# A change to a kernel

A Trainium2 kernel in raw Bass for eight cores. Each change is traced through the code before it is run; then its result is given, and at the end why.

## The inputs

From the reference program:

~~~python
kernel_name = 'mk_decoder_preln_d1_seqx_r8_8c12b9'
~~~

The reference program's inputs, by name, type and shape, before any split over the cores:

~~~text
x: float32 [8, 128, 512]
ctx_4096: float32 [8, 128, 512]
mask_BxSxS2_bk0: bool [8, 128, 128]
L0_attn_Wq: float32 [512, 512]
L0_attn_Wk: float32 [128, 512]
L0_attn_Wv: float32 [128, 512]
L0_attn_Wo: float32 [512, 512]
L0_xattn_position_bias: float32 [32, 128, 128]
L0_xattn_ln_weight: float32 [512]
L0_xattn_w_q: float32 [4096, 512]
L0_xattn_w_k: float32 [4096, 512]
L0_xattn_w_v: float32 [4096, 512]
L0_xattn_w_out: float32 [512, 4096]
L0_ffn_weight: float32 [512, 512]
L0_ffn_bias: float32 [512]
L0_ffn_lora_A: float32 [3, 16, 512]
L0_ffn_lora_B: float32 [3, 512, 16]
L0_ffn_lora_start_indices: int32 [4]
~~~

## The kernel

This version passes the check below. Parts that the changes do not touch are left out, as marked.

~~~python
from contextlib import ExitStack
import concourse.bass as bass
from concourse import mybir
F32 = mybir.dt.float32
F32R = mybir.dt.float32r
U8 = mybir.dt.uint8
I32 = mybir.dt.int32
ALU = mybir.AluOpType
ACT = mybir.ActivationFunctionType
AX = mybir.AxisListType
CORES = 8
P = 128
D = 512
EC = D // P
EPS = 1e-5
# ... lines 16 to 24 stand in the diff
WCOLS = EC * D
RANK = 48
LOW = 64
# ... lines 28 to 37 stand in the diff
C_SINQ, C_COSK, C_SINK = C_COSQ + SD, C_COSQ + 2 * SD, C_COSQ + 3 * SD
NCONST = C_COSQ + 4 * SD
def build(nc, x, ctxt, loads, posbias, mask, lnw, ffn, ffn_bias, lora, starts, consts, out):
    with ExitStack() as ctx:
        def sb(name, shape, dt=F32, scope=ctx):
            return scope.enter_context(nc.sbuf_tensor(name, shape, dt))
        def sem(name):
# ... lines 45 to 52 stand in the diff
        ident, causal = cst[:, C_IDENT:C_IDENT + P], cst[:, C_CAUSAL:C_CAUSAL + P]
        cT = sb("cT", [P, D])
        cTH, cTL = sb("cTH", [P, D], F32R), sb("cTL", [P, D], F32R)
# ... lines 56 to 58 left out
        xTH, xTL = sb("xTH", [P, D], F32R), sb("xTL", [P, D], F32R)
        xT = sb("xT", [P, D])
# ... lines 61 to 71 stand in the diff
        shift = sb("shift", [P, 1])
        rms, mhalf = sb("rms", [P, 1]), sb("mhalf", [P, 1])
        lnw_b, bias_b = sb("lnw_b", [P, D]), sb("bias_b", [P, D])
        mask8 = sb("mask8", [P, P], U8)
        madd, valid = sb("madd", [P, P]), sb("valid", [P, 1])
        lora_in = sb("lora_in", [LROWS, 2 * D + 2])
        la, lb, rowc = lora_in[:, 0:D], lora_in[:, D:2 * D], lora_in[:, 2 * D:2 * D + 2]
# ... lines 79 to 95 stand in the diff
        QT = [sb(f"QT{i}", [P, D], scope=ca) for i in range(2)]
        cP = [sb(f"cP{i}", [P, D], scope=ca) for i in range(2)]
# ... lines 98 to 102 left out
        s_ring = [[sem(f"ring_loaded{i}_half{h}") for h in range(2)] for i in range(RING)]
        s_x, s_const, s_ctx, s_small, s_lora = (sem(n) for n in (
            "x_loaded", "consts_loaded", "ctx_loaded", "small_loaded", "lora_loaded"))
        s_lnw, s_bias, s_mask, s_ffn = (sem(n) for n in ("lnw_loaded", "bias_loaded", "mask_loaded", "ffn_loaded"))
# ... lines 107 to 113 stand in the diff
        half_set, ms_step, rms_ready = sem("half_set"), sem("mean_square"), sem("rms_ready")
        xn_done, x_t = sem("x_normalised"), sem("x_transposed")
# ... lines 116 to 133 stand in the diff
        ones_set, w_sum, f_sum, shift_done, f_shift = (sem(n) for n in (
            "ones_set", "weff_summed", "ffn_column_sums", "shift", "ffn_shifted"))
        def at_least(eng, s, n):
            if n > 0:
                eng.wait_ge(s, n)
        def slot(w):
            i = LOADS.index(w)
            return ring[i % RING], s_ring[i % RING], 16 * (i // RING + 1)
        def blocks(ap, n=GH):
# ... lines 143 to 155 stand in the diff
                    for i in range(n)]
        def cols(heads):
            return slice(heads[0] * P, (heads[-1] + 1) * P)
        def wait_high(eng, w, h):
            eng.wait_ge(w_hi, 2 * SPLITS.index(w) + h + 1)
        def wait_low(eng, w, h):
            n = 2 * SPLITS.index(w) + h + 1
            eng.wait_ge(w_lo_dve, n)
            eng.wait_ge(w_lo_pool, n)
# ... lines 165 to 167 left out
        def chunk(t, e, n=D):
            return t[:, e * n:(e + 1) * n]
        def width(kind):
            return 2 * SKV * SD if kind == "SKV" else D
        def low(eng, e_, w, e, done):
# ... lines 173 to 175 left out
            e_.tensor_tensor(chunk(WL[j % SETS], e, n), chunk(r, e, n), chunk(WH[j % SETS], e, n).bitcast(F32), ALU.subtract)\
              .then_inc(done, 1)
# ... lines 178 to 216 stand in the diff
                sp.dma_start(out[:, c], acc[:, c]).then_inc(s_out, 16)
            sp.wait_ge(s_out, 2 * 16)
        @block.tensor
        def _(pe):
            mm = nc.tensor.matmul
            def transposes(src, dst, n, done):
# ... lines 223 to 244 stand in the diff
                for e in range(EC):
                    if e % 2 == 0:
                        pe.wait_ge(s[e // 2], loaded)
# ... lines 248 to 250 left out
                i.then_inc(done, 1)
            def project(kind, g):
                n = PROJ.index((kind, g))
                if n >= 2:
                    k, h = PROJ[n - 2]
                    if k == "V":
                        pe.wait_ge(v_out, h + 1)
# ... lines 258 to 363 stand in the diff
                    i = mm(bS[g % 2][:, c], QT[g % 2][:, c], KT[:, k], start=True, stop=True)
# ... lines 365 to 372 stand in the diff
                        c = slice(h * P, (h + 1) * P)
                        i = nc.tensor.transpose(b[:, c], cP[g % 2][:, c], ident)
                    i.then_inc(c_t, 1)
            def c_values(g):
                if g == 0:
                    pe.wait_ge(v_out, GROUPS)
# ... lines 379 to 389 left out
            def c_output(g, half):
                H, L = split_of(("O", g))
                heads = range(2 * half, 2 * half + 2)
                n = [n for n, part, *_b in parts(g) if heads[0] in part][0]
# ... lines 394 to 400 stand in the diff
                for h in heads:
                    mm(bOUT[:], chunk(OTL[g % 2], h, P), chunk(H, h), start=False, stop=False)
                wait_low(pe, ("O", g), half)
# ... lines 404 to 409 left out
            for g in range(GROUPS - 2):
# ... lines 411 to 416 left out
                if g:
# ... lines 418 to 423 stand in the diff
            c_output(last - 3, 0)
# ... lines 425 to 443 left out
            for i in range(2):
# ... lines 445 to 454 left out
                pe.wait_ge(weff_lo, EC)
# ... lines 456 to 459 left out
        def _(act):
# ... lines 461 to 482 stand in the diff
                if kind == "Q":
                    at_least(act, c_s, g - 1)
                dst = KT[:, g * D:(g + 1) * D] if kind == "K" else QT[g % 2][:]
# ... lines 486 to 540 stand in the diff
                act.wait_ge(c_max, g + 1)
                for h in range(GH):
                    c = cP[g % 2][:, h * P:(h + 1) * P]
                    i = nc.scalar.activation(c, c, ACT.Exp, bias=cmax[g % 2][:, h:h + 1],
                                             accum_out=csum[g % 2][:, h:h + 1])
                i.then_inc(c_exp, 1)
            def c_out_hi(g):
                at_least(act, c_out, g - 1)
                for n, heads, _t, b in parts(g):
                    act.wait_ge(c_pv, n)
                    copy(OTH[g % 2][:, cols(heads)], b[:, cols(heads)]).then_inc(c_ohi, 1)
# ... lines 552 to 557 stand in the diff
                if g:
# ... lines 559 to 568 left out
            act.wait_ge(weff_done, EC)
# ... lines 570 to 576 stand in the diff
        @block.vector
        def _(dve):
            v = nc.vector
# ... lines 580 to 590 left out
            def values_out(g):
                dve.wait_ge(proj_done, PROJ.index(("V", g)) + 1)
                v.tensor_copy(V[:, g * D:(g + 1) * D], bP[1][:]).then_inc(v_out, 1)
# ... lines 594 to 706 stand in the diff
            stats(1, acc)
# ... lines 708 to 710 left out
            v.tensor_tensor(acc[:], acc[:], row[:], ALU.add).then_inc(hadd, 1)
            dve.wait_ge(rms_ready, 1)
            dve.wait_ge(s_lnw, 16)
# ... lines 714 to 722 stand in the diff
                at_least(dve, c_t, g - 1)
                v.tensor_tensor(cP[g % 2][:], bS[g % 2][:], chunk(pb[g // 4], g % 4), ALU.add).then_inc(c_add, 1)
                dve.wait_ge(c_add, g + 1)
                v.tensor_reduce(cmax[g % 2][:], blocks(cP[g % 2][:]), AX.X, ALU.max, negate=True).then_inc(c_max, 1)
# ... lines 727 to 747 left out
            for g in range(GROUPS - 2):
# ... lines 749 to 754 left out
                if g:
# ... lines 756 to 765 stand in the diff
            c_add_max(last)
# ... lines 767 to 772 left out
            lows("O", 7)
# ... lines 774 to 780 stand in the diff
                v.tensor_tensor(row[:, c], bOUT[:, c], acc[:, c], ALU.add).then_inc(xn_done, 1)
            dve.wait_ge(xn_done, 4)
# ... lines 783 to 802 left out
        def _(pool):
# ... lines 804 to 816 left out
            def lows(kind, g=0):
                for e in range(1, EC, 2):
                    low(pool, g_, (kind, g), e, w_lo_pool)
            def bias_mask(g):
                pool.wait_ge(madd_done, 1)
                pool.wait_ge(s_pb[g // 4], 16)
                c = blocks(chunk(pb[g // 4], g % 4))
                g_.tensor_tensor(c, c, bcast(madd[:], GH), ALU.add).then_inc(bm_done, 1)
            def c_normalise(g):
                pool.wait_ge(c_rv, g + 1)
                c = blocks(cP[g % 2][:])
# ... lines 828 to 863 stand in the diff
            rsqrt(2)
# ... lines 865 to 869 left out
    low, high = 1024 / 4.0, 1024 / 1.0
# ... lines 871 to 888 left out
def kernel(**inputs):
# ... lines 890 to 893 left out
    def on_partitions(wT):
        return wT.reshape(EC, P, -1).transpose(1, 0, 2).reshape(P, -1)
# ... lines 896 to 906 stand in the diff
        "ffn_bias": a["L0_ffn_bias"],
# ... lines 908 to 929 left out
~~~

## The check

Each version is built for the chip and then run in the instruction-level simulator with its race detector on. The run must end, and the outputs must be finite and agree with the reference within bounds. A version can fail by a data race, a semaphore race, a deadlock, NaN or inf, wrong values, a read of memory that it has not written, or a refusal by the build. The simulator fills memory that was never written with NaN and refuses most reads of bytes that still belong to an earlier tile. The race detector takes semaphore waits and drains, with what follows from them, as order. Queue order serves between TensorE's matmuls and transposes, except in the row-tile case below; on another engine it does not order a compute instruction's write after an earlier compute instruction's read, whatever the distance. It also counts as data races, when nothing orders them, two engines on one PSUM bank and 32-partition quadrant, reads included; two matmuls from different row tiles of one tiling mode into one bank and quadrant; and two Pool instructions in which different Q7 cores both read or both write the same 16 partitions, the cores being counted from each operand's start partition. A wait on an engine's compute instruction covers its earlier compute instructions. Most reads of SBUF or PSUM bytes last written under another tensor's name are refused, padding included.

## Change 1, to the kernel above

~~~diff
--- before.py
+++ after.py
@@ -16,9 +16,11 @@
 MASKED = -1e30
 SH, SKV, SD = 32, 8, 16
 GR = SH // SKV
-PARTS = 4
-SROWS = PARTS * SD
-STEPS = 8
+SPAD = 2 * SD
+BLK = 2
+TILES = SKV // BLK
+STEPS = SKV
+WARMERS = 24
 SSCALE = SD ** -0.5
 XH, GH = 32, 4
 GROUPS = XH // GH
@@ -28,10 +30,10 @@
 LROWS = LOW + RANK
 PROJ = [(k, g) for g in range(GROUPS) for k in "KV"] + [("Q", g) for g in range(GROUPS)]
 KQ = [p for p in PROJ if p[0] != "V"]
-LOADS = PROJ[:2] + [("SQ", 0), ("SKV", 0)] + PROJ[2:2 * GROUPS - 2] + [("SO", 0)] + PROJ[2 * GROUPS - 2:2 * GROUPS + 2]
-for _g in range(GROUPS + 2):
-    LOADS = LOADS + [("Q", _g + 2)] * (_g + 2 < GROUPS) + [("O", _g - 2)] * (_g >= 2)
-SPLITS = [w for w in LOADS if w[0] not in "KQ"]
+LOADS = [("SQ", 0), ("SKV", 0)] + PROJ[:2 * GROUPS - 4] + [("SO", 0)] + PROJ[2 * GROUPS - 4:2 * GROUPS + 4]
+for _g in range(GROUPS):
+    LOADS = LOADS + [("O", _g)] + [("Q", _g + 4)] * (_g + 4 < GROUPS)
+SPLITS = [w for w in LOADS if w[0] in ("V", "O")]
 SETS = 3
 RING = 7
 C_IDENT, C_CAUSAL, C_COSQ = 0, P, 2 * P
@@ -45,8 +47,9 @@
             return ctx.enter_context(nc.semaphore(name))
         bank = [ctx.enter_context(nc.psum_tensor(f"bank{i}", [P, D], F32)) for i in range(8)]
         bP, bS, bT, bO, bJ, bW = bank[0:2], bank[2:4], bank[4], bank[5], bank[6], bank[7]
+        bSS = [bank[2], bank[3], bank[6], bank[7]]
         bSUM = bank[3]
-        bOT, bOUT, bL = bank[5], bank[6], (bank[2], bank[3], bank[7], bank[4])
+        bOT, bOUT, bL = bank[5], bank[6], bank[7]
         acc = sb("acc", [P, D])
         row = sb("row", [P, D])
         cst = sb("cst", [P, NCONST])
@@ -61,11 +64,14 @@
         KT = sb("KT", [P, XH * P])
         V = sb("V", [P, XH * P])
         qs = ExitStack()
-        qpad, qT = sb("qpad", [P, SH * SROWS], scope=qs), sb("qT", [P, SH * SROWS], F32R, qs)
+        qpad, qT = sb("qpad", [P, SH * SPAD], scope=qs), sb("qT", [P, SH * SPAD], scope=qs)
         qs.close()
+        ffn_w = sb("ffn_w", [P, WCOLS])
+        wsum = sb("wsum", [P, D])[:]
+        ps = ExitStack()
+        sPT = [sb(f"sPT{i}", [P, D], scope=ps) for i in range(STEPS)]
+        ps.close()
         pb = [sb(f"pb{i}", [P, GROUPS // 2 * D]) for i in range(2)]
-        weff = sb("weff", [P, WCOLS])
-        ffn_w = sb("ffn_w", [P, WCOLS])
         st6 = sb("st6", [P, 18])
         mv = sb("mv", [P, 6])
         veps, rstd = sb("veps", [P, 3]), sb("rstd", [P, 3])
@@ -79,17 +85,17 @@
         lA, lBH, lBL = sb("lA", [LROWS, D], F32R), sb("lBH", [LROWS, D], F32R), sb("lBL", [LROWS, D], F32R)
         st_i, st_f = sb("st_i", [LROWS, 4], I32), sb("st_f", [LROWS, 4])
         cnt, coef = sb("cnt", [LROWS, 5]), sb("coef", [LROWS, 1])
-        ones, wsum = madd, ffn_w[:, 0:D]
+        ones = madd
+        warm = sb("warm", [P, P])
         sa = ExitStack()
-        kpad, kT = sb("kpad", [P, D], scope=sa), sb("kT", [P, D], F32R, sa)
+        kpad, kT = sb("kpad", [P, SKV * SPAD], scope=sa), sb("kT", [P, SKV * SPAD], scope=sa)
         kr = [sb(f"kr{i}", [P, P], scope=sa) for i in range(2)]
-        qr = sb("qr", [P, D], scope=sa)
-        vS = sb("vS", [P, P], scope=sa)
-        sP = [sb(f"sP{i}", [P, D], scope=sa) for i in range(3)]
-        sPT = [sb(f"sPT{i}", [P, D], scope=sa) for i in range(2)]
-        smax = [sb(f"smax{i}", [P, 4], scope=sa) for i in range(3)]
+        qr = [sb(f"qr{i}", [P, D], scope=sa) for i in range(2)]
+        vpad = sb("vpad", [P, SKV * SPAD], scope=sa)
+        sP = [sb(f"sP{i}", [P, D], scope=sa) for i in range(4)]
+        smax = [sb(f"smax{i}", [P, 4], scope=sa) for i in range(4)]
         ssum, srec = sb("ssum", [P, SH], scope=sa), sb("srec", [P, SH], scope=sa)
-        so = sb("so", [P, D], scope=sa)
+        rx, rT, soT = (sb(n, [P, D], scope=sa) for n in ("rx", "rT", "soT"))
         sa.close()
         FH, FL = WH[len(SPLITS) % SETS], WL[len(SPLITS) % SETS]
         ca = ExitStack()
@@ -107,7 +113,7 @@
         s_pb = [sem(f"posbias_loaded{i}") for i in range(2)]
         s_out = sem("out_stored")
         proj_done, kq_out, v_out = (sem(n) for n in ("projected", "kq_evacuated", "v_evacuated"))
-        x_hi, x_lo, x_out = sem("x_high"), sem("x_low"), sem("x_evacuated")
+        x_out = sem("x_evacuated")
         w_hi, w_lo_dve, w_lo_pool = sem("weights_high"), sem("weights_low_dve"), sem("weights_low_pool")
         ctx_hi, ctx_lo = sem("ctx_high"), sem("ctx_low")
         st_done, mv_done, ve_done, rstd_done = (sem(n) for n in ("stats", "moments", "var_eps", "rstd"))
@@ -116,18 +122,19 @@
         hid, hadd = sem("hidden"), sem("hidden_added")
         p_sq, p_skv, q_part, q_rope, k_part, k_rope, v_self = (sem(n) for n in (
             "self_q", "self_kv", "q_part", "q_rope", "k_part", "k_rope", "self_v_evac"))
-        q_zero, q_hi, q_lo, k_hi, k_lo = (sem(n) for n in ("q_zeroed", "q_high", "q_low", "k_high", "k_low"))
+        warm_set, pad_zero = sem("warm_set"), sem("pads_zeroed")
         q_t, k_t, qt_dve, qt_act, kt_out = (sem(n) for n in (
             "q_transposed", "k_transposed", "qT_evac_dve", "qT_evac_act", "kT_evac"))
         s_s, s_add, s_max, s_exp, s_t, s_pt, s_pv = (sem(n) for n in (
             "s_scores", "s_masked", "s_max", "s_exp", "s_transposed", "s_pt_evac", "s_pv"))
-        o_rec, o_norm, p_so, so_add = (sem(n) for n in ("o_recip", "o_norm", "self_out", "self_added"))
+        o_rec, o_rx, o_t, o_rt, o_norm, p_so, so_add = (sem(n) for n in (
+            "o_recip", "o_recip_wide", "o_recip_transposed", "o_recip_evac", "o_norm", "self_out", "self_added"))
         valid_done, madd_done, bm_done = sem("valid_done"), sem("mask_add"), sem("bias_mask")
         c_s, c_add, c_max, c_exp, c_rec, c_rv, c_norm, c_t, c_pt, c_pv, c_ohi, c_olo, c_out = (sem(n) for n in (
             "c_scores", "c_added", "c_max", "c_exp", "c_recip", "c_recip_valid", "c_norm", "c_transposed", "c_pt_evac",
             "c_pv", "c_ohigh", "c_olow", "c_out"))
-        co, co_done, l_zero, l_hi, l_lo, l_mm, l_out, weff_done = (sem(n) for n in (
-            "coef", "lora_scaled", "lora_zeroed", "lora_high", "lora_low", "lora_mm", "lora_evac", "weff_done"))
+        co, co_done, l_zero, l_hi, l_lo, l_mm, weff_done = (sem(n) for n in (
+            "coef", "lora_scaled", "lora_zeroed", "lora_high", "lora_low", "lora_mm", "weff_done"))
         bias_add, f_y, f_o = sem("bias_added"), sem("ffn_mm"), sem("ffn_sum")
         weff_hi, weff_lo = sem("weff_high"), sem("weff_low")
         out_hi, out_lo = sem("out_high"), sem("out_low")
@@ -143,13 +150,6 @@
             return ap.rearrange("p (n t) -> p n t", n=n)
         def bcast(ap, n):
             return ap.unsqueeze(1).to_broadcast([P, n, ap.shape[1]])
-        def heads_of(G, j):
-            kv = 2 * j + G // GR
-            return kv, GR * kv + G % GR
-        def part(t, first, step):
-            return t[:].rearrange("p (n c d) -> p n c d", c=PARTS, d=SD)[:, :, first:first + step + 1:step]
-        def twice(ap, n):
-            return blocks(ap, n).unsqueeze(2).to_broadcast([P, n, 2, SD])
         def parts(g):
             n = 2 if g == GROUPS - 1 else 1
             return [(g + i + 1, range(i * GH // n, (i + 1) * GH // n), (bT, bank[7])[i], (bank[2], bank[0])[i] if n > 1 else bOT)
@@ -178,39 +178,44 @@
         block = ctx.enter_context(nc.Block())
         @block.sync
         def _(sp):
-            sp.dma_start(cT[:], ctxt).then_inc(s_ctx, 16)
+            sp.dma_start(acc[:], x).then_inc(s_x, 16)
+            sp.dma_start(cst[:], consts).then_inc(s_const, 16)
             for i, (kind, g) in enumerate(LOADS):
                 if i >= RING:
                     w = LOADS[i - RING]
-                    if w[0] in "KQ":
+                    if w[0] in ("V", "O"):
+                        wait_low(sp, w, 1)
+                    elif w[0] in ("K", "Q"):
                         sp.wait_ge(proj_done, PROJ.index(w) + 1)
                     else:
-                        wait_low(sp, w, 1)
+                        sp.wait_ge({"SQ": p_sq, "SKV": p_skv, "SO": p_so}[w[0]], 1)
                 r, s, _n = slot((kind, g))
                 src = loads[kind]
-                if kind in "KVQO":
+                if kind in ("K", "V", "Q", "O"):
                     src = src[g]
                 n = src.shape[1] // 2
                 for h in range(2):
                     sp.dma_start(r[:, h * n:(h + 1) * n], src[:, h * n:(h + 1) * n]).then_inc(s[h], 16)
-                if (kind, g) == ("K", 0):
-                    sp.dma_start(acc[:], x).then_inc(s_x, 16)
-                    sp.dma_start(cst[:], consts).then_inc(s_const, 16)
-                if (kind, g) == ("K", 3):
+                if kind == "SKV":
+                    sp.dma_start(cT[:], ctxt).then_inc(s_ctx, 16)
+                if (kind, g) == ("K", 5):
+                    sp.dma_start(lnw_b[:], lnw.partition_broadcast(P)).then_inc(s_lnw, 16)
+                if kind == "SO":
+                    sp.dma_start(mask8[:], mask).then_inc(s_mask, 16)
+                if (kind, g) == ("Q", 0):
+                    sp.wait_ge(s_pv, 1)
+                    sp.dma_start(pb[0][:], posbias[0]).then_inc(s_pb[0], 16)
+                if (kind, g) == ("Q", 2):
                     sp.dma_start(st_i[:], starts.partition_broadcast(LROWS)).then_inc(s_small, 16)
                     sp.dma_start(lora_in[:], lora).then_inc(s_lora, 16)
-                if (kind, g) == ("K", 5):
-                    sp.dma_start(lnw_b[:], lnw.partition_broadcast(P)).then_inc(s_lnw, 16)
+                if (kind, g) == ("O", 0):
+                    sp.wait_ge(s_pv, 2)
+                    sp.dma_start(pb[1][:], posbias[1]).then_inc(s_pb[1], 16)
+                if (kind, g) == ("Q", 4):
+                    sp.wait_ge(s_s, BLK)
+                    sp.dma_start(ffn_w[:], ffn).then_inc(s_ffn, 16)
+                if (kind, g) == ("Q", 6):
                     sp.dma_start(bias_b[:], ffn_bias.partition_broadcast(P)).then_inc(s_bias, 16)
-                if (kind, g) == ("V", 4):
-                    sp.dma_start(mask8[:], mask).then_inc(s_mask, 16)
-                    sp.wait_ge(q_t, GR)
-                    sp.dma_start(pb[0][:], posbias[0]).then_inc(s_pb[0], 16)
-                if (kind, g) == ("Q", 1):
-                    sp.wait_ge(s_s, STEPS)
-                    sp.dma_start(pb[1][:], posbias[1]).then_inc(s_pb[1], 16)
-                if (kind, g) == ("Q", 2):
-                    sp.dma_start(ffn_w[:], ffn).then_inc(s_ffn, 16)
             for i in range(2):
                 c = slice(i * D // 2, (i + 1) * D // 2)
                 sp.wait_ge(f_o, i + 1)
@@ -223,22 +228,28 @@
                 for e in range(n):
                     i = nc.tensor.transpose(dst[:, e * P:(e + 1) * P], src[:, e * P:(e + 1) * P], ident)
                 i.then_inc(done, 1)
-            def split_product(out_ap, w, rows, done):
+            def split_product(out_ap, w, done):
                 H, L = split_of(w)
-                n = width(w[0])
-                aH, aL, high, low = (xTH, xTL, x_hi, x_lo) if rows else (cTH, cTL, ctx_hi, ctx_lo)
-                pe.wait_ge(high, max(rows, 1))
+                pe.wait_ge(ctx_hi, 1)
                 for e in range(EC):
                     if e % 2 == 0:
                         wait_high(pe, w, e // 2)
-                    mm(out_ap, chunk(aH, e, P), chunk(H, e, n), start=e == 0, stop=False)
-                pe.wait_ge(low, max(rows, 1))
+                    mm(out_ap, chunk(cTH, e, P), chunk(H, e), start=e == 0, stop=False)
+                pe.wait_ge(ctx_lo, 1)
                 for e in range(EC):
-                    mm(out_ap, chunk(aL, e, P), chunk(H, e, n), start=False, stop=False)
+                    mm(out_ap, chunk(cTL, e, P), chunk(H, e), start=False, stop=False)
                 for e in range(EC):
                     if e % 2 == 0:
                         wait_low(pe, w, e // 2)
-                    i = mm(out_ap, chunk(aH, e, P), chunk(L, e, n), start=False, stop=e == EC - 1)
+                    i = mm(out_ap, chunk(cTH, e, P), chunk(L, e), start=False, stop=e == EC - 1)
+                i.then_inc(done, 1)
+            def plain_product(out_ap, w, lhsT, done):
+                r, s, loaded = slot(w)
+                n = width(w[0])
+                for e in range(EC):
+                    if e % 2 == 0:
+                        pe.wait_ge(s[e // 2], loaded)
+                    i = mm(out_ap, chunk(lhsT, e, P), chunk(r, e, n), start=e == 0, stop=e == EC - 1)
                 i.then_inc(done, 1)
             def turned_product(out, w, rhs, done):
                 r, s, loaded = slot(w)
@@ -258,106 +269,106 @@
                     else:
                         pe.wait_ge(kq_out, KQ.index((k, h)) + 1)
                 if kind == "V":
-                    split_product(bP[n % 2][:], (kind, g), 0, proj_done)
+                    split_product(bP[n % 2][:], (kind, g), proj_done)
                 elif kind == "K":
                     pe.wait_ge(s_ctx, 16)
                     turned_product(bP[n % 2], (kind, g), cT, proj_done)
                 else:
-                    pe.wait_ge(x_out, 1)
+                    pe.wait_ge(x_out, 2)
                     turned_product(bP[n % 2], (kind, g), xT, proj_done)
             def lora_product(e):
                 pe.wait_ge(l_hi, 2)
                 pe.wait_ge(l_lo, 2)
-                mm(bL[e][:], chunk(lA, e, P), lBH[:], start=True, stop=False)
-                mm(bL[e][:], chunk(lA, e, P), lBL[:], start=False, stop=True).then_inc(l_mm, 1)
-            def self_project():
-                split_product(bW[:], ("SQ", 0), 1, p_sq)
-                split_product(bO[:, 0:2 * P], ("SKV", 0), 1, p_skv)
-            def self_turn_q():
-                pe.wait_ge(q_lo, 1)
-                pe.wait_ge(x_lo, 1)
-                for r, b in enumerate((bS[0], bS[1], bT, bJ)):
-                    transposes(qpad[:, r * D:(r + 1) * D], b, 4, q_t)
-            def self_turn_k():
-                pe.wait_ge(k_lo, 1)
-                pe.wait_ge(q_part, 3)
-                transposes(kpad, bW, 4, k_t)
-            def s_scores(G):
-                rows, r = slice(SROWS * (G // GR), SROWS * (G // GR + 1)), G % GR
-                if G == 0:
+                if e == 0:
+                    pe.wait_ge(so_add, 1)
+                at_least(pe, weff_done, e)
+                mm(bL[:], chunk(lA, e, P), lBH[:], start=True, stop=False)
+                mm(bL[:], chunk(lA, e, P), lBL[:], start=False, stop=True).then_inc(l_mm, 1)
+            def self_turn():
+                pe.wait_ge(q_rope, 1)
+                for i in range(2):
+                    transposes(qpad[:, i * D:(i + 1) * D], bS[i], 4, q_t)
+                pe.wait_ge(k_rope, 1)
+                transposes(kpad, bJ, BLK, k_t)
+            def s_scores(b):
+                if b == 0:
+                    pe.wait_ge(qt_dve, 1)
+                    pe.wait_ge(qt_act, 1)
                     pe.wait_ge(kt_out, 1)
-                if G < 4:
-                    pe.wait_ge((qt_dve, qt_act)[r // 2], r % 2 + 1)
-                at_least(pe, s_add, G - 1)
-                for j in range(4):
-                    c = slice(j * P, (j + 1) * P)
-                    i = mm(bS[G % 2][:, c], chunk(qT, r)[rows, c], kT[rows, c], start=True, stop=True)
+                    pe.wait_ge(q_part, 3)
+                else:
+                    pe.wait_ge(s_add, TILES * b)
+                for r in range(GR):
+                    for j in range(TILES):
+                        rows = slice(SPAD * j, SPAD * (j + 1))
+                        i = mm(bSS[j][:, r * P:(r + 1) * P], chunk(qT, BLK * r + b, P)[rows], chunk(kT, b, P)[rows],
+                               start=True, stop=True)
                 i.then_inc(s_s, 1)
             def s_probs_t(G):
                 pe.wait_ge(s_exp, G + 1)
-                if G == 0:
-                    pe.wait_ge(qt_act, 1)
                 at_least(pe, s_pt, G)
-                transposes(sP[G % 3], bT, 4, s_t)
-            def s_values(G):
-                pe.wait_ge(s_pt, G + 1)
-                if G == 0:
-                    pe.wait_ge(v_self, 1)
+                transposes(sP[G % 4], bT, 4, s_t)
+            def s_values(b):
+                pe.wait_ge(s_pt, TILES * (b + 1))
+                if b == 0:
+                    pe.wait_ge(v_self, BLK)
                     pe.wait_ge(k_part, 3)
-                for j in range(4):
-                    kv, head = heads_of(G, j)
-                    i = mm(bO[:, head * SD:(head + 1) * SD], sPT[G % 2][:, j * P:(j + 1) * P],
-                           vS[:, kv * SD:(kv + 1) * SD], start=True, stop=True)
+                for j in range(TILES):
+                    G = TILES * b + j
+                    i = mm(bO[SPAD * j:SPAD * (j + 1), :], vpad[:, G * SPAD:(G + 1) * SPAD], sPT[G][:],
+                           start=b == 0, stop=b == BLK - 1)
                 i.then_inc(s_pv, 1)
-            def self_output():
-                pe.wait_ge(kt_out, 1)
-                split_product(bW[:], ("SO", 0), 2, p_so)
-            project("K", 0)
+            def self_turn_sums():
+                pe.wait_ge(o_rx, 1)
+                pe.wait_ge(s_add, STEPS)
+                transposes(rx, bJ, GR, o_t)
+            pe.wait_ge(warm_set, 1)
+            for _i in range(WARMERS):
+                mm(bW[:, 0:P], warm[:], warm[:], start=True, stop=True)
             pe.wait_ge(s_const, 16)
             pe.wait_ge(xn_done, 1)
             transposes(row, bJ, EC, x_t)
+            pe.wait_ge(x_out, 1)
+            plain_product(bW[:], ("SQ", 0), xT, p_sq)
+            plain_product(bO[:, 0:2 * P], ("SKV", 0), xT, p_skv)
+            project("K", 0)
+            self_turn()
+            s_scores(0)
             project("V", 0)
-            self_project()
             project("K", 1)
+            s_probs_t(0)
             project("V", 1)
-            self_turn_q()
-            self_turn_k()
+            s_probs_t(1)
             project("K", 2)
-            s_scores(0)
             s_scores(1)
+            s_probs_t(2)
             project("V", 2)
-            for G in range(STEPS):
-                if G + 2 < STEPS:
-                    s_scores(G + 2)
-                s_probs_t(G)
-                if G:
-                    s_values(G - 1)
-                if G < STEPS - 1:
-                    project(*PROJ[6 + G])
-            s_values(STEPS - 1)
+            s_probs_t(3)
+            s_values(0)
+            project("K", 3)
+            s_probs_t(4)
+            project("V", 3)
+            s_probs_t(5)
+            project("K", 4)
+            s_probs_t(6)
+            project("V", 4)
+            s_probs_t(7)
+            project("K", 5)
+            s_values(1)
+            self_turn_sums()
+            project("V", 5)
+            pe.wait_ge(o_norm, 1)
+            plain_product(bW[:], ("SO", 0), soT, p_so)
+            project("K", 6)
             project("V", 6)
-            pe.wait_ge(o_norm, 1)
-            pe.wait_ge(qt_act, 2)
-            transposes(so, bJ, EC, x_t)
-            pe.wait_ge(s_add, STEPS)
-            lora_product(0)
-            lora_product(1)
-            self_output()
+            pe.wait_ge(xn_done, 2)
+            transposes(row, bJ, EC, x_t)
             project("K", 7)
             project("V", 7)
-            pe.wait_ge(xn_done, 2)
-            pe.wait_ge(x_lo, 2)
-            transposes(row, bJ, EC, x_t)
-            pe.wait_ge(so_add, 1)
-            pe.wait_ge(s_pt, STEPS)
-            lora_product(2)
             project("Q", 0)
             project("Q", 1)
-            lora_product(3)
             def c_scores(g):
                 pe.wait_ge(kq_out, GROUPS + g + 1)
-                if g < 2:
-                    pe.wait_ge(l_out, g + 1)
                 at_least(pe, c_add, g - 1)
                 for h in range(GH):
                     c, k = slice(h * P, (h + 1) * P), slice((GH * g + h) * P, (GH * g + h + 1) * P)
@@ -365,8 +376,8 @@
                 i.then_inc(c_s, 1)
             def c_probs_t(g):
                 pe.wait_ge(c_norm, g + 1)
-                if g == 0:
-                    pe.wait_ge(l_out, EC)
+                if g == GROUPS - 1:
+                    pe.wait_ge(weff_done, EC)
                 at_least(pe, c_pt, g)
                 for _n, heads, b, _v in parts(g):
                     for h in heads:
@@ -394,7 +405,7 @@
                 pe.wait_ge(c_ohi, n)
                 wait_high(pe, ("O", g), half)
                 if (g, half) == (0, 0):
-                    pe.wait_ge(x_out, 1)
+                    pe.wait_ge(x_out, 2)
                 for h in heads:
                     mm(bOUT[:], chunk(OTH[g % 2], h, P), chunk(H, h), start=(g, h) == (0, 0), stop=False)
                 pe.wait_ge(c_olo, n)
@@ -418,6 +429,7 @@
                     c_values(g - 1)
                 if g >= 2:
                     c_output(g - 2, 1)
+                    lora_product(g - 2)
             last = GROUPS - 1
             c_probs_t(last - 2)
             c_scores(last)
@@ -461,22 +473,20 @@
             def copy(dst, src):
                 return nc.scalar.activation(dst, src, ACT.Copy)
             def high(kind, g=0):
-                j, n = SPLITS.index((kind, g)), 2 * width(kind)
+                j, n = SPLITS.index((kind, g)), 2 * D
                 r, s, loaded = slot((kind, g))
                 if j >= SETS:
                     k, h = SPLITS[j - SETS]
                     if k == "O":
                         act.wait_ge(c_out, h + 1)
-                    elif k in "KVQ":
+                    else:
                         act.wait_ge(proj_done, PROJ.index((k, h)) + 1)
-                    else:
-                        act.wait_ge({"SQ": p_sq, "SKV": p_skv, "SO": p_so}[k], 1)
                 for i in range(2):
                     act.wait_ge(s[i], loaded)
                     copy(chunk(WH[j % SETS], i, n), chunk(r, i, n)).then_inc(w_hi, 1)
-            def rows_high(n):
+            def rows_out(n):
                 act.wait_ge(x_t, n)
-                copy(xTH[:], bJ[:]).then_inc(x_hi, 1)
+                copy(xT[:], bJ[:]).then_inc(x_out, 1)
             def turned_out(kind, g):
                 n = PROJ.index((kind, g))
                 act.wait_ge(proj_done, n + 1)
@@ -486,55 +496,44 @@
                 copy(dst, bP[n % 2][:]).then_inc(kq_out, 1)
             def s_exps(G):
                 act.wait_ge(s_max, G + 1)
-                for j in range(4):
-                    _kv, head = heads_of(G, j)
-                    c = sP[G % 3][:, j * P:(j + 1) * P]
-                    i = nc.scalar.activation(c, c, ACT.Exp, bias=smax[G % 3][:, j:j + 1],
-                                             accum_out=ssum[:, head:head + 1])
+                for r in range(GR):
+                    c, k = sP[G % 4][:, r * P:(r + 1) * P], SKV * r + BLK * (G % TILES) + G // TILES
+                    i = nc.scalar.activation(c, c, ACT.Exp, bias=smax[G % 4][:, r:r + 1], accum_out=ssum[:, k:k + 1])
                 i.then_inc(s_exp, 1)
+            rows_out(1)
             act.wait_ge(s_ctx, 16)
             copy(cTH[:], cT[:]).then_inc(ctx_hi, 1)
+            turned_out("K", 0)
+            act.wait_ge(q_t, 2)
+            copy(qT[:, D:2 * D], bS[1][:]).then_inc(qt_act, 1)
+            act.wait_ge(k_t, 1)
+            copy(kT[:], bJ[:, 0:SKV * SPAD]).then_inc(kt_out, 1)
             high("V", 0)
-            turned_out("K", 0)
-            rows_high(1)
-            high("SQ")
-            high("SKV")
+            s_exps(0)
             high("V", 1)
-            act.wait_ge(q_rope, 1)
-            act.wait_ge(q_zero, 1)
-            copy(part(qpad, 0, 2).bitcast(F32R), twice(qr[:], SH)).then_inc(q_hi, 1)
+            s_exps(1)
             turned_out("K", 1)
-            act.wait_ge(k_rope, 1)
-            copy(part(kpad, 0, 1).bitcast(F32R), twice(kr[0][:], SKV)).then_inc(k_hi, 1)
-            for i, b in enumerate((bT, bJ)):
-                act.wait_ge(q_t, i + 3)
-                copy(qT[:, (i + 2) * D:(i + 3) * D], b[:]).then_inc(qt_act, 1)
-            act.wait_ge(k_t, 1)
-            copy(kT[:], bW[:]).then_inc(kt_out, 1)
+            s_exps(2)
             high("V", 2)
+            s_exps(3)
             turned_out("K", 2)
-            s_exps(0)
-            for G in range(STEPS):
-                if G % 2 and G > 1:
-                    turned_out("K", 3 + G // 2)
-                if G + 1 < STEPS:
-                    s_exps(G + 1)
-                if G == 0:
-                    turned_out("K", 3)
-                if G == STEPS - 2:
-                    act.wait_ge(s_lora, 16)
-                    copy(lA[:], la).then_inc(l_hi, 1)
-                    act.wait_ge(co_done, 1)
-                    copy(lBH[:], lb).then_inc(l_hi, 1)
-                if G == STEPS - 1:
-                    high("SO")
-                if G % 2 == 0:
-                    high("V", 3 + G // 2)
-            rows_high(2)
+            s_exps(4)
+            high("V", 3)
+            s_exps(5)
+            turned_out("K", 3)
+            s_exps(6)
+            high("V", 4)
+            s_exps(7)
+            turned_out("K", 4)
+            high("V", 5)
+            act.wait_ge(o_t, 1)
+            copy(rT[:], bJ[:]).then_inc(o_rt, 1)
+            turned_out("K", 5)
+            high("V", 6)
+            turned_out("K", 6)
             high("V", 7)
+            rows_out(2)
             turned_out("K", 7)
-            act.wait_ge(x_t, 3)
-            copy(xT[:], bJ[:]).then_inc(x_out, 1)
             turned_out("Q", 0)
             turned_out("Q", 1)
             def c_exps(g):
@@ -552,6 +551,11 @@
             highs = [(), (), (("O", 1),), (("O", 2),), (("O", 3), ("O", 4)), (("O", 5),)]
             for g in range(GROUPS - 2):
                 c_exps(g)
+                if g == 0:
+                    act.wait_ge(s_lora, 16)
+                    copy(lA[:], la).then_inc(l_hi, 1)
+                    act.wait_ge(co_done, 1)
+                    copy(lBH[:], lb).then_inc(l_hi, 1)
                 if g == 1:
                     high("O", 0)
                 turned_out("Q", g + 2)
@@ -570,7 +574,7 @@
             act.wait_ge(c_out, GROUPS - 2)
             for i in range(2):
                 c = slice(2 * i * D, 2 * (i + 1) * D)
-                copy(FH[:, c], weff[:, c]).then_inc(weff_hi, 1)
+                copy(FH[:, c], ffn_w[:, c]).then_inc(weff_hi, 1)
             for i, b in enumerate((bT, bank[7])):
                 act.wait_ge(x_t, 4 + i)
                 copy(xTH[:, 2 * i * P:2 * (i + 1) * P], b[:, 0:2 * P]).then_inc(out_hi, 1)
@@ -594,113 +598,91 @@
             def lows(kind, g=0):
                 for e in range(0, EC, 2):
                     low(dve, v, (kind, g), e, w_lo_dve)
-            def self_q_out(i):
-                dve.wait_ge(q_t, i + 1)
-                v.tensor_copy(qT[:, i * D:(i + 1) * D], bS[i][:]).then_inc(qt_dve, 1)
             def s_mask_max(G):
-                dve.wait_ge(s_s, G + 1)
-                at_least(dve, s_t, G - 2)
-                v.scalar_tensor_tensor(out=blocks(sP[G % 3][:]), in0=blocks(bS[G % 2][:]), scalar=SSCALE,
-                                       in1=bcast(causal, 4), op0=ALU.mult, op1=ALU.add).then_inc(s_add, 1)
+                dve.wait_ge(s_s, G // TILES + 1)
+                at_least(dve, s_t, G - 3)
+                v.scalar_tensor_tensor(out=blocks(sP[G % 4][:]), in0=blocks(bSS[G % TILES][:]), scalar=SSCALE,
+                                       in1=bcast(causal, GR), op0=ALU.mult, op1=ALU.add).then_inc(s_add, 1)
                 dve.wait_ge(s_add, G + 1)
-                v.tensor_reduce(smax[G % 3][:], blocks(sP[G % 3][:]), AX.X, ALU.max, negate=True).then_inc(s_max, 1)
+                v.tensor_reduce(smax[G % 4][:], blocks(sP[G % 4][:]), AX.X, ALU.max, negate=True).then_inc(s_max, 1)
             def s_probs_out(G):
                 dve.wait_ge(s_t, G + 1)
-                at_least(dve, s_pv, G - 1)
-                v.tensor_copy(sPT[G % 2][:], bT[:]).then_inc(s_pt, 1)
-            def rows_low(n):
-                dve.wait_ge(x_hi, n)
-                v.tensor_tensor(xTL[:], bJ[:], xTH[:].bitcast(F32), ALU.subtract).then_inc(x_lo, 1)
-            def lora_out(e):
-                dve.wait_ge(l_mm, e + 1)
-                v.tensor_copy(chunk(weff, e), bL[e][:]).then_inc(l_out, 1)
-            dve.wait_ge(ctx_hi, 1)
-            v.tensor_tensor(cTL[:], cT[:], cTH[:].bitcast(F32), ALU.subtract).then_inc(ctx_lo, 1)
+                v.tensor_copy(sPT[G][:], bT[:]).then_inc(s_pt, 1)
+            v.memset(warm[:], 0.0).then_inc(warm_set, 1)
             dve.wait_ge(s_x, 16)
             stats(0, acc)
             moments(0)
             normalise(0).then_inc(xn_done, 1)
-            lows("V", 0)
-            rows_low(1)
-            lows("SQ")
-            values_out(0)
-            lows("SKV")
             h2 = SD // 2
             cosq, sinq, cosk, sink = (cst[:, c:c + SD] for c in (C_COSQ, C_SINQ, C_COSK, C_SINK))
             def over(ap):
                 return ap.unsqueeze(1).unsqueeze(1).to_broadcast([P, GR, SKV, ap.shape[1]])
             q = bW[:].rearrange("p (k r d) -> p r k d", k=SKV, r=GR)
-            q0, q1 = (t[:].rearrange("p (r k d) -> p r k d", k=SKV, r=GR) for t in (qr, so))
+            q0, q1 = (t[:].rearrange("p (r k d) -> p r k d", k=SKV, r=GR) for t in qr)
             dve.wait_ge(s_const, 16)
             dve.wait_ge(p_sq, 1)
             v.tensor_tensor(q0, q, over(cosq), ALU.mult).then_inc(q_part, 1)
             v.tensor_tensor(q1[:, :, :, 0:h2], q[:, :, :, h2:SD], over(sinq[:, 0:h2]), ALU.mult).then_inc(q_part, 1)
             v.tensor_tensor(q1[:, :, :, h2:SD], q[:, :, :, 0:h2], over(sinq[:, h2:SD]), ALU.mult).then_inc(q_part, 1)
             dve.wait_ge(q_part, 3)
-            v.tensor_tensor(qr[:], qr[:], so[:], ALU.add).then_inc(q_rope, 1)
-            lows("V", 1)
+            dve.wait_ge(pad_zero, 1)
+            v.tensor_tensor(blocks(qpad[:], SH)[:, :, 0:SD], blocks(qr[0][:], SH), blocks(qr[1][:], SH), ALU.add)\
+             .then_inc(q_rope, 1)
             k, k0, k1 = blocks(bO[:, 0:P], SKV), blocks(kr[0][:], SKV), blocks(kr[1][:], SKV)
             dve.wait_ge(p_skv, 1)
             v.tensor_tensor(k0, k, bcast(cosk, SKV), ALU.mult).then_inc(k_part, 1)
             v.tensor_tensor(k1[:, :, 0:h2], k[:, :, h2:SD], bcast(sink[:, 0:h2], SKV), ALU.mult).then_inc(k_part, 1)
             v.tensor_tensor(k1[:, :, h2:SD], k[:, :, 0:h2], bcast(sink[:, h2:SD], SKV), ALU.mult).then_inc(k_part, 1)
             dve.wait_ge(k_part, 3)
-            v.tensor_tensor(kr[0][:], kr[0][:], kr[1][:], ALU.add).then_inc(k_rope, 1)
-            dve.wait_ge(q_hi, 1)
-            ql, kh = blocks(qpad[:], SH), part(kpad, 0, 1)
-            v.tensor_tensor(ql[:, :, SD:2 * SD], blocks(qr[:], SH), ql[:, :, 0:SD], ALU.subtract).then_inc(q_lo, 1)
-            dve.wait_ge(k_hi, 1)
-            v.tensor_tensor(part(kpad, 2, 1), twice(kr[0][:], SKV), kh, ALU.subtract).then_inc(k_lo, 1)
-            v.tensor_copy(vS[:], bO[:, P:2 * P]).then_inc(v_self, 1)
-            self_q_out(0)
-            self_q_out(1)
+            dve.wait_ge(pad_zero, 2)
+            v.tensor_tensor(blocks(kpad[:], SKV)[:, :, 0:SD], k0, k1, ALU.add).then_inc(k_rope, 1)
+            dve.wait_ge(pad_zero, 3)
+            for b in range(BLK):
+                v.tensor_copy(blocks(vpad[:, b * P:(b + 1) * P], TILES)[:, :, b * SD:(b + 1) * SD],
+                              blocks(bO[:, P + b * TILES * SD:P + (b + 1) * TILES * SD], TILES)).then_inc(v_self, 1)
+            dve.wait_ge(ctx_hi, 1)
+            v.tensor_tensor(cTL[:], cT[:], cTH[:].bitcast(F32), ALU.subtract).then_inc(ctx_lo, 1)
+            dve.wait_ge(q_t, 1)
+            v.tensor_copy(qT[:, 0:D], bS[0][:]).then_inc(qt_dve, 1)
+            s_mask_max(0)
+            lows("V", 0)
+            s_mask_max(1)
+            s_mask_max(2)
+            s_mask_max(3)
+            values_out(0)
+            lows("V", 1)
+            s_probs_out(0)
             values_out(1)
+            s_probs_out(1)
             lows("V", 2)
-            s_mask_max(0)
-            s_mask_max(1)
-            for G in range(STEPS):
-                if G + 2 < STEPS:
-                    s_mask_max(G + 2)
-                s_probs_out(G)
-                if G % 2 == 0:
-                    values_out(2 + G // 2)
-                if G == STEPS - 3:
-                    dve.wait_ge(s_small, 16)
-                    dve.wait_ge(s_lora, 16)
-                    v.tensor_copy(st_f[:], st_i[:]).then_inc(co, 1)
-                    dve.wait_ge(co, 1)
-                    v.tensor_scalar(cnt[:, 0:4], st_f[:], rowc[:, 0:1], None, ALU.is_le).then_inc(co, 1)
-                    dve.wait_ge(co, 2)
-                    v.tensor_reduce(cnt[:, 4:5], cnt[:, 0:4], AX.X, ALU.add).then_inc(co, 1)
-                    dve.wait_ge(co, 3)
-                    v.tensor_scalar(coef[:], cnt[:, 4:5], rowc[:, 1:2], None, ALU.is_equal).then_inc(co, 1)
-                    dve.wait_ge(co, 4)
-                    v.tensor_scalar(lb, lb, coef[:, 0:1], None, ALU.mult).then_inc(co_done, 1)
-                if G == STEPS - 2:
-                    dve.wait_ge(l_hi, 1)
-                    v.tensor_tensor(lA[LOW:LROWS], la[LOW:LROWS], lA[LOW:LROWS].bitcast(F32), ALU.subtract).then_inc(l_lo, 1)
-                    dve.wait_ge(l_hi, 2)
-                    dve.wait_ge(l_zero, 1)
-                    v.tensor_tensor(lBL[0:RANK], lb[0:RANK], lBH[0:RANK].bitcast(F32), ALU.subtract).then_inc(l_lo, 1)
-                if G == STEPS - 1:
-                    dve.wait_ge(s_exp, STEPS)
-                    v.reciprocal(srec[:], ssum[:]).then_inc(o_rec, 1)
-                    dve.wait_ge(o_rec, 1)
-                    dve.wait_ge(s_pv, STEPS)
-                    v.tensor_tensor(blocks(so[:], SH), blocks(bO[:], SH), srec[:].unsqueeze(2).to_broadcast([P, SH, SD]),
-                                    ALU.mult).then_inc(o_norm, 1)
-                    lows("SO")
-                if G % 2 == 0:
-                    lows("V", 3 + G // 2)
-                if G == 2:
-                    dve.wait_ge(s_mask, 16)
-                    v.tensor_reduce(valid[:], mask8[:], AX.X, ALU.max).then_inc(valid_done, 1)
-                    v.tensor_scalar(madd[:], mask8[:], 1.0, -MASKED, ALU.subtract, ALU.mult).then_inc(madd_done, 1)
-            rows_low(2)
-            values_out(6)
-            lora_out(0)
-            lora_out(1)
-            lows("V", 7)
+            s_mask_max(4)
+            s_probs_out(2)
+            s_mask_max(5)
+            values_out(2)
+            s_probs_out(3)
+            s_mask_max(6)
+            lows("V", 3)
+            s_probs_out(4)
+            s_mask_max(7)
+            values_out(3)
+            s_probs_out(5)
+            lows("V", 4)
+            s_probs_out(6)
+            values_out(4)
+            s_probs_out(7)
+            dve.wait_ge(s_exp, STEPS)
+            v.reciprocal(srec[:], ssum[:]).then_inc(o_rec, 1)
+            dve.wait_ge(o_rec, 1)
+            v.tensor_copy(blocks(rx[:], SH), srec[:].unsqueeze(2).to_broadcast([P, SH, SD])).then_inc(o_rx, 1)
+            lows("V", 5)
+            dve.wait_ge(s_pv, BLK)
+            dve.wait_ge(o_rt, 1)
+            v.tensor_tensor(soT[:], bO[:], rT[:], ALU.mult).then_inc(o_norm, 1)
+            values_out(5)
+            dve.wait_ge(s_mask, 16)
+            v.tensor_reduce(valid[:], mask8[:], AX.X, ALU.max).then_inc(valid_done, 1)
+            v.tensor_scalar(madd[:], mask8[:], 1.0, -MASKED, ALU.subtract, ALU.mult).then_inc(madd_done, 1)
+            lows("V", 6)
             dve.wait_ge(p_so, 1)
             v.tensor_tensor(acc[:], bW[:], acc[:], ALU.add).then_inc(so_add, 1)
             dve.wait_ge(so_add, 1)
@@ -714,9 +696,26 @@
             dve.wait_ge(hadd, 1)
             v.scalar_tensor_tensor(out=row[:], in0=row[:], scalar=rms[:, 0:1], in1=lnw_b[:],
                                    op0=ALU.mult, op1=ALU.mult).then_inc(xn_done, 1)
+            values_out(6)
+            lows("V", 7)
             values_out(7)
-            lora_out(2)
-            lora_out(3)
+            def lora_parts():
+                dve.wait_ge(s_small, 16)
+                dve.wait_ge(s_lora, 16)
+                v.tensor_copy(st_f[:], st_i[:]).then_inc(co, 1)
+                dve.wait_ge(co, 1)
+                v.tensor_scalar(cnt[:, 0:4], st_f[:], rowc[:, 0:1], None, ALU.is_le).then_inc(co, 1)
+                dve.wait_ge(co, 2)
+                v.tensor_reduce(cnt[:, 4:5], cnt[:, 0:4], AX.X, ALU.add).then_inc(co, 1)
+                dve.wait_ge(co, 3)
+                v.tensor_scalar(coef[:], cnt[:, 4:5], rowc[:, 1:2], None, ALU.is_equal).then_inc(co, 1)
+                dve.wait_ge(co, 4)
+                v.tensor_scalar(lb, lb, coef[:, 0:1], None, ALU.mult).then_inc(co_done, 1)
+                dve.wait_ge(l_hi, 1)
+                v.tensor_tensor(lA[LOW:LROWS], la[LOW:LROWS], lA[LOW:LROWS].bitcast(F32), ALU.subtract).then_inc(l_lo, 1)
+                dve.wait_ge(l_hi, 2)
+                dve.wait_ge(l_zero, 1)
+                v.tensor_tensor(lBL[0:RANK], lb[0:RANK], lBH[0:RANK].bitcast(F32), ALU.subtract).then_inc(l_lo, 1)
             def c_add_max(g):
                 dve.wait_ge(c_s, g + 1)
                 dve.wait_ge(bm_done, g + 1)
@@ -756,10 +755,13 @@
                     c_out_lo(g - 1)
                 for w in late[g]:
                     lows(*w)
-                if 1 <= g <= EC:
-                    e = g - 1
+                if g == 0:
+                    lora_parts()
+                if g >= 2:
+                    e = g - 2
                     dve.wait_ge(s_ffn, 16)
-                    v.tensor_tensor(chunk(weff, e), chunk(weff, e), chunk(ffn_w, e), ALU.add).then_inc(weff_done, 1)
+                    dve.wait_ge(l_mm, e + 1)
+                    v.tensor_tensor(chunk(ffn_w, e), bL[:], chunk(ffn_w, e), ALU.add).then_inc(weff_done, 1)
             last = GROUPS - 1
             c_probs_out(last - 2)
             c_reciprocal(last - 1)
@@ -774,7 +776,7 @@
             c_out_lo(last)
             for e in range(EC):
                 dve.wait_ge(weff_hi, e // 2 + 1)
-                v.tensor_tensor(chunk(FL, e), chunk(weff, e), chunk(FH, e).bitcast(F32), ALU.subtract).then_inc(weff_lo, 1)
+                v.tensor_tensor(chunk(FL, e), chunk(ffn_w, e), chunk(FH, e).bitcast(F32), ALU.subtract).then_inc(weff_lo, 1)
             dve.wait_ge(c_out, GROUPS)
             for i in range(2):
                 c = slice(i * D // 2, (i + 1) * D // 2)
@@ -828,36 +830,36 @@
                 g_.tensor_tensor(c, c, crec[g % 2][:].unsqueeze(2).to_broadcast([P, GH, P]), ALU.mult)\
                   .then_inc(c_norm, 1)
             g_.memset(mhalf[:], -0.5).then_inc(half_set, 1)
-            g_.memset(qpad[:], 0.0).then_inc(q_zero, 1)
-            g_.memset(lBL[:].bitcast(F32), 0.0).then_inc(l_zero, 1)
+            for t in (qpad, kpad, vpad):
+                g_.memset(t[:], 0.0).then_inc(pad_zero, 1)
             pool.wait_ge(half_set, 1)
             rsqrt(0)
-            for w in SPLITS[:SPLITS.index(("O", 0))]:
-                lows(*w)
-                if w in (("V", 4), ("V", 5)):
-                    bias_mask(2 * (w[1] - 4))
-                    bias_mask(2 * (w[1] - 4) + 1)
+            g_.memset(lBL[:].bitcast(F32), 0.0).then_inc(l_zero, 1)
+            for g in range(GROUPS - 1):
+                lows("V", g)
             rsqrt(1)
             rms_factor()
-            bias_mask(GROUPS // 2)
+            lows("V", GROUPS - 1)
+            for g in range(GROUPS // 2):
+                bias_mask(g)
             early = [(), (), (), (), (), (("O", 4),), (), ()]
             late = [(), (("O", 0),), (("O", 1),), (("O", 2),), (("O", 3),), (("O", 5),), (), (("O", 6), ("O", 7))]
             for g in range(GROUPS):
                 for w in early[g]:
                     lows(*w)
                 c_normalise(g)
-                if g + GROUPS // 2 + 1 < GROUPS:
-                    bias_mask(g + GROUPS // 2 + 1)
-                if g == GROUPS // 2 - 1:
+                if GROUPS // 2 <= g + 2 < GROUPS:
+                    bias_mask(g + 2)
+                if g == GROUPS - 2:
                     pool.wait_ge(bm_done, GROUPS)
                     g_.memset(ones[:], 1.0).then_inc(ones_set, 1)
                 for w in late[g]:
                     lows(*w)
-                if EC <= g + 1 < 2 * EC - 1:
-                    e = g + 2 - EC
+                if EC < g + 1 < 2 * EC:
+                    e = g + 1 - EC
                     pool.wait_ge(weff_done, e + 1)
                     at_least(pool, w_sum, e - 1)
-                    g_.tensor_tensor(wsum, chunk(weff, 0) if e == 1 else wsum, chunk(weff, e), ALU.add).then_inc(w_sum, 1)
+                    g_.tensor_tensor(wsum, chunk(ffn_w, 0) if e == 1 else wsum, chunk(ffn_w, e), ALU.add).then_inc(w_sum, 1)
             pool.wait_ge(s_bias, 16)
             pool.wait_ge(xn_done, 4)
             g_.tensor_tensor(acc[:], row[:], bias_b[:], ALU.add).then_inc(bias_add, 1)
@@ -896,11 +898,12 @@
     def groups(w):
         return np.stack([on_partitions(w[g * D:(g + 1) * D].T) for g in range(GROUPS)])
     w_out = a["L0_xattn_w_out"].T.reshape(GROUPS, GH, P, D).transpose(0, 2, 1, 3).reshape(GROUPS, P, WCOLS)
+    w_so = a["L0_attn_Wo"].T.reshape(BLK, TILES, GR, SD, D).transpose(1, 0, 3, 2, 4).reshape(P, WCOLS)
     kv = np.concatenate([a["L0_attn_Wk"].T, a["L0_attn_Wv"].T], axis=1)
     shared = {
         "wK": groups(a["L0_xattn_w_k"]), "wV": groups(a["L0_xattn_w_v"]), "wQ": groups(a["L0_xattn_w_q"]),
         "wO": w_out,
-        "wSQ": on_partitions(a["L0_attn_Wq"].T), "wSKV": on_partitions(kv), "wSO": on_partitions(a["L0_attn_Wo"].T),
+        "wSQ": on_partitions(a["L0_attn_Wq"].T), "wSKV": on_partitions(kv), "wSO": w_so,
         "posbias": a["L0_xattn_position_bias"].reshape(2, XH // 2, P, P).transpose(0, 2, 1, 3).reshape(2, P, -1),
         "lnw": a["L0_xattn_ln_weight"],
         "ffn": on_partitions(a["L0_ffn_weight"].T),
~~~

### Trace

1. Hunks in order.
- Constants: SPAD 32, BLK 2, TILES 4, STEPS 8; new `LOADS`; `SPLITS` only V and O.
- Banks: `bSS` = banks 2, 3, 6, 7; `bL` = bank 7.
- SBUF: `qpad`/`qT` shrink; `ffn_w` follows `qs.close()`; eight `sPT` lie under `pb`; `weff` goes; `warm`, `vpad`, `rx`, `rT`, `soT` come in.
- Semaphores: `x_hi`, `x_lo`, `l_out` go; `warm_set`, `pad_zero`, `o_rx`, `o_t`, `o_rt` come.
- SP: new order and ring waits.
- PE: `plain_product`, 32-row score tiles, 32-column value tiles, a new schedule, `lora_product` moved.
- ACT: `rows_out`, `s_exps`, schedule, `ffn_w` for `weff`.
- DVE: pads, `rx`, `soT`, `lora_parts`, weff into `ffn_w`.
- Pool: pads, `bias_mask`, `wsum`.
- Host: `w_so` permuted.

2. Overlays. `qpad` and `qT` are 32·32·4 = 4096 bytes each, so `ffn_w` (8192) covers them. Its DMA follows `sp.wait_ge(s_s, BLK)`, both score passes done; these wait on `qt_dve`, `qt_act`, `kt_out`, which come after the transposes. `pb[0]` covers `sPT[0..3]` and waits `s_pv` 1; `pb[1]` covers `sPT[4..7]` and waits `s_pv` 2. Closed. SBUF use falls by roughly 5 KiB outside `sa`.

3. Score tiles. Is there a row-tile bank conflict? Tile j uses rows 32j to 32j+31 and writes `bSS[j]`, a bank per row tile. Bank 2 and 3 readers are covered by `qt_dve`/`qt_act`, bank 6 by `kt_out`, bank 7 by `q_part` 3. For b = 1 `s_add` 4 covers all four reads. The Trainium skill's TensorE page lists start partitions 0/32/64/96 for tiles, so row 96 is legal there. Closed.

4. Value tiles. G = 4b+j writes `bO[32j:32j+32, :]`, `start` at b = 0 only. The skill's PSUM page says `first_mm` clears bank × written quadrants, so the four groups are independent and b = 1 adds. The old contents of `bO` are released by `v_self` 2 and `k_part` 3.

5. Head mapping. `qT` chunk 2r+b holds heads of kv 4b+j at row 32j, and `kT` chunk b agrees. `vpad` block G has its values at columns 16b, giving output row 32j+16b+d. `ssum` column 8r+2j+b widens to `rx` column 128r+32j+16b+d, which transposes to the same row. `w_so` as (j,b,d,r,D) matches rows and chunk r. Correct, including b = 1, j = 3, r = 3.

6. Ring and SP. Indices: 0 SQ, 1 SKV, 2 K0 … 13 V5, 14 SO, 15 K6, 18 V7, 19 Q0, 23 O0, 34 O7. Load 7 (V2) waits `p_sq`, load 8 `p_skv`, load 14 V2's lows, load 19 K5 then `s_pv` 1, load 21 `p_so`, load 34 O2's lows. Does SP wait on something that needs a later load? `s_pv` 1 needs `sPT[0..3]` and projections through V2; `s_pv` 2 needs work through K5; both are loaded already. No cycle.

7. Middle schedule. PE runs K5, `s_values(1)`, `self_turn_sums`, V5, then waits `o_norm`. DVE gives `o_rx`, then lows V5, then waits `s_pv` 2 and `o_rt`. ACT runs high V5, waits `o_t`, gives `o_rt`, then turns K5. K6 needs K5 evacuated, which follows. V7 needs `v_out` 7, which DVE gives in `values_out(6)` before lows V7. `bJ` is free for `rx` because of `s_add` 8, and for the second `row` transpose because `o_norm` follows `o_rt`. Closed.

8. LoRA. PE calls `lora_product(g - 2)` for g = 2..5. Product 0 waits `so_add`, later ones `weff_done` e. DVE waits `l_mm` e+1 and writes `ffn_w` chunk e. `c_probs_t(7)`, which uses bank 7, waits `weff_done` 4. Pool reads at g = 4, 5, 6 with `weff_done` 2, 3, 4. `bias_mask(4..7)` comes at Pool g = 2..5, and `c_add_max(4)` needs `c_normalise(2)` before it, as far as the printed lines show. Closed.

9. Counts of `x_t`. Before, PE ran `transposes(row, bJ, EC, x_t)`, `transposes(so, bJ, EC, x_t)` and `transposes(row, bJ, EC, x_t)`: each ends with `i.then_inc(done, 1)`, so 3. After, the `so` one is gone and `self_turn_sums` uses `o_t`: the printed total is 2. `rows_out(1)` and `rows_out(2)` match 1 and 2. What of later waits on the same semaphore?

10. The final ACT loop is context, unaltered: `for i, b in enumerate((bT, bank[7])): act.wait_ge(x_t, 4 + i)`. It needs 4 and then 5. The final transposes stand in left-out lines, but the old count bounds them: starting at 3, the wait for 4 must be met by the first half and 5 by the second, one increment each. Two increments for each half would have let the second wait pass before its transposes, which would race in the passing version. Those lines are not changed by the diff.

11. New count: 2, then 3 after the first half, 4 after the second. ACT's i = 0 wait for 4 is met only after both halves, and its i = 1 wait for 5 is never met. No printed added line increments `x_t` elsewhere. Without the second copy `out_hi` stays at 1; the high half of the output rows feeding the FFN product does not arrive, so at the least ACT never finishes and `f_y`, `f_o` and SP's output store are held behind it.

12. Remaining places. `FH` uses 16 % 3 = 1, last held by O5 (index 13), and ACT waits `c_out` 6: right. The warm matmuls read a memset tile after `warm_set`. `pad_zero` 1, 2, 3 match the Pool order of `qpad`, `kpad`, `vpad`.

13. Weighing. The new layouts and overlays close; a build refusal has no printed support. The stale `4 + i` on `x_t` holds on every schedule, so the forecast is that the run stops with ACT waiting for 5 against a count of 4.

Verdict before the run: it deadlocks (chance of passing: 4 in 100).

### Result

The version deadlocked.

~~~text
DeadlockException: Deadlock detected!
simulate(): machine quiescent with 11 timeline(s) still parked — deadlock:
  Core 0: ACT is stuck at I-1465 (Activation, kernel.py:474): x_transposed (Sem143) is 4 and must be >= 5. Everything found on this core that adds to it has run; PE I-1184 (Matmult, kernel.py:229) is the last in program order.
  Core 0: PL is stuck at I-1982 (TensorTensor, kernel.py:809): var_eps (Sem137) is 2 and must be >= 3. DVE I-1832 (TensorScalarPtr, kernel.py:590) would add 1, but comes 2 instructions after I-1828, where DVE is stuck.
  Core 0: DVE is stuck at I-1828 (TensorTensor, kernel.py:789): out_high (Sem202) is 1 and must be >= 2. ACT I-1465 (Activation, kernel.py:474) would add 1, but ACT is stuck at it.
  Core 0: PE is stuck at I-1194 (EventSemaphore, just before kernel.py:462): out_high (Sem202) is 1 and must be >= 2. ACT I-1465 (Activation, kernel.py:474) would add 1, but ACT is stuck at it.
  Core 0: SP is stuck at I-176 (DMACopy, kernel.py:222): ffn_sum (Sem199) is 0 and must be >= 1. DVE I-1841 (Tens
~~~

## Trying a fix

Steps 9 to 11 found this fault: ACT's I-1465 waits for x_transposed (Sem143) at 5 and holds 4, since the transposes of `so` went and `4 + i` stayed. The DVE and PE lines, out_high 1 against 2, and PL's var_eps follow from it; the SP line is cut. The repair lowers the wait to `3 + i`.

~~~diff
--- before.py
+++ after.py
@@ -577,5 +577,5 @@
                 copy(FH[:, c], ffn_w[:, c]).then_inc(weff_hi, 1)
             for i, b in enumerate((bT, bank[7])):
-                act.wait_ge(x_t, 4 + i)
+                act.wait_ge(x_t, 3 + i)
                 copy(xTH[:, 2 * i * P:2 * (i + 1) * P], b[:, 0:2 * P]).then_inc(out_hi, 1)
         @block.vector
~~~

The two `row` transposes give `x_t` 2 and the final halves likely give 3 and 4, so `3 + i` meets each half and no more; the message's final 4 agrees. The new risk is a left-out DVE line that counts `x_t` with the old numbers too, or a race or wrong value in the tail that the deadlock hid. DVE did get past its own final low part up to out_high, which leaves the count itself fairly safe. Chance of passing: 80 in 100.

The patched version passed the check.

The pass confirms that `3 + i` meets both halves and that no later fault was hidden; it says nothing of a chip, where the patched version was not run. The patch cures the fault and gives up no overlap. The forecast's "DVE did get past its own final low part" is too strong: DVE was still stuck at `out_high`. The counts of 3 and 4 for the final halves were an inference, since those transposes stand in left-out lines.

## Why change 1 failed

The rule that decides the case is that a wait above the total of all increments on its semaphore is never met. It comes from the code and the message. Before the change, the second of the three printed calls, `transposes(so, bJ, EC, x_t)`, protected the unchanged tail by bringing the count up to what it asks for. A chip would hang as well: the Trainium skill's page on hangs names unsatisfiable semaphore waits as a cause.

The trace in hindsight. The forecast of the trace was right, and steps 9 to 11 decided it. Step 10 rested on left-out lines for the final transposes and bounded them from the old count; the message and the pass of the patched version bear that out. Step 2's "SBUF use falls by roughly 5 KiB outside `sa`" holds as a rough figure: `weff` frees 8192 bytes, `wsum` adds 2048 and `warm` 512, a net fall of 5632, while the smaller `qpad` and `qT` do not count, because in both versions the tiles laid over them reach at least as far. The pass of the patched version settles the other places for the simulator only: score tiles, value tiles, overlays and the ring order.

To carry over. When a change removes or renames one producer of a cumulative semaphore, recount every later absolute wait on that semaphore, the unchanged tail lines included.
